# A change to a kernel

A Trainium2 kernel in raw Bass. Each change is traced through the code before it is run; then its result is given, and at the end why.

## The inputs

From the reference program:

~~~python
kernel_name = 'mk_macaron_d1_jaxref_r8_393d83'
_drawn_inputs = setup_inputs
def setup_inputs(seed: int=0):
    np.random.seed(seed)
    _w = jnp.asarray
    def _L0_attn_setup():
        import math
        import jax, jax.numpy as jnp
        import numpy as np
        BATCH, LENGTH, D_MODEL, D_STATE = (8, 256, 128, 64)
        DT_MIN, DT_MAX = (0.001, 0.1)
        key = jax.random.key(seed)
        k1, k2, k3, k4 = jax.random.split(key, 4)
        x = jax.random.normal(k1, (BATCH, LENGTH, D_MODEL), dtype=jnp.float32)
        log_dt = jax.random.uniform(k2, (D_MODEL,), dtype=jnp.float32) * (math.log(DT_MAX) - math.log(DT_MIN)) + math.log(DT_MIN)
        scale = 1.0 / math.sqrt(D_STATE)
        B = jax.random.normal(k3, (D_MODEL, D_STATE), dtype=jnp.float32) * scale
        C = jax.random.normal(k4, (D_MODEL, D_STATE), dtype=jnp.float32) * scale
        D = jnp.ones((D_MODEL,), dtype=jnp.float32)
        return {'x': x, 'log_dt': log_dt, 'B': B, 'C': C, 'D': D}
    _L0_attn_in = _L0_attn_setup()
    def _L0_ffn_setup():
        import jax, jax.numpy as jnp
        import numpy as np
        N_EMBD = 128
        N_EXPERTS = 8
        TOP_K = 2
        B, T = (4, 256)
        key = jax.random.key(seed)
        ks = jax.random.split(key, 8)
        C, E, H = (N_EMBD, N_EXPERTS, 4 * N_EMBD)
        s_in = 1.0 / np.sqrt(C)
        s_hid = 1.0 / np.sqrt(H)
        x = jax.random.normal(ks[0], (B, T, C), dtype=jnp.float32)
        W1 = jax.random.uniform(ks[1], (E, C, H), minval=-s_in, maxval=s_in, dtype=jnp.float32)
        b1 = jax.random.uniform(ks[2], (E, H), minval=-s_in, maxval=s_in, dtype=jnp.float32)
        W2 = jax.random.uniform(ks[3], (E, H, C), minval=-s_hid, maxval=s_hid, dtype=jnp.float32)
        b2 = jax.random.uniform(ks[4], (E, C), minval=-s_hid, maxval=s_hid, dtype=jnp.float32)
        Wg = jax.random.uniform(ks[5], (C, E), minval=-s_in, maxval=s_in, dtype=jnp.float32)
        bg = jax.random.uniform(ks[6], (E,), minval=-s_in, maxval=s_in, dtype=jnp.float32)
        return {'x': x, 'W1': W1, 'b1': b1, 'W2': W2, 'b2': b2, 'Wg': Wg, 'bg': bg}
    _L0_ffn_in = _L0_ffn_setup()
    _d = {'L0_attn_x': _L0_attn_in['x'], 'L0_attn_log_dt': _L0_attn_in['log_dt'], 'L0_attn_B': _L0_attn_in['B'], 'L0_attn_C': _L0_attn_in['C'], 'L0_attn_D': _L0_attn_in['D'], 'L0_ffn_W1': _L0_ffn_in['W1'], 'L0_ffn_b1': _L0_ffn_in['b1'], 'L0_ffn_W2': _L0_ffn_in['W2'], 'L0_ffn_b2': _L0_ffn_in['b2'], 'L0_ffn_Wg': _L0_ffn_in['Wg'], 'L0_ffn_bg': _L0_ffn_in['bg']}
    _x0 = _d['L0_attn_x']
    _d['L0_attn_x'] = jax.random.normal(jax.random.fold_in(jax.random.key(seed), 1), (16, 256, 128), dtype=_x0.dtype)
    del _x0
    return _d
def setup_inputs(seed=0):
    import zlib
    import numpy as np
    out = dict(_drawn_inputs(seed))
    spreads = {'L0_attn_D': (1.0, 0.2)}
    factors = {'L0_attn_log_dt': 64.0,
     'L0_attn_B': 64.0,
     'L0_attn_C': 64.0,
     'L0_ffn_b1': 5.063,
     'L0_ffn_b2': 4.234}
    for name, (base, spread) in spreads.items():
        noise = np.random.default_rng([zlib.crc32(name.encode()), seed]).standard_normal(out[name].shape)
        drawn = base * np.exp(spread * noise) if base else spread * noise
        out[name] = jnp.asarray(drawn.astype(out[name].dtype))
    for name, factor in factors.items():
        out[name] = (out[name] * factor).astype(out[name].dtype)
    return out
~~~

## The kernel

This version passes the check below. Parts that the changes do not touch are left out, as marked.

~~~python
import concourse.bass as bass
from concourse import mybir
from contextlib import ExitStack
P = 128
BATCH, LENGTH, D = 16, 256, 128
N_STATE = 64
E, HID, TOP_K = 8, 512, 2
HC = HID // P
NT = BATCH * LENGTH // P
G = 2
TG = NT // G
# ... lines 12 to 24 stand in the diff
KPAD = LENGTH + P
CB = 32
TC = 16
T_PARTS = D // TC
T_PLACES = T_PARTS - 1
def toeplitz_place(part, g):
    return part if part not in (0, T_PARTS - 1) else (0 if part else (0 if g == 0 else 2))
def conv_blocks(g):
    return [0, 1, 2, 3] if g == 0 else [1, 2, 3, 0]
def run_rounds(eng, base, blocks, straight=False):
    if straight:
        for r in range(ROUNDS):
            blocks(base + r * ROUND, r, r == 0, r == ROUNDS - 1)
        return
    blocks(base, 0, True, False)
    with eng.Fori(1, ROUNDS - 1) as r:
        blocks(r * ROUND + base, r, False, False)
    blocks(base + (ROUNDS - 1) * ROUND, ROUNDS - 1, False, True)
def block_steps(base, end):
    return [(u, base + u) for u in range(NB - (ROUNDS - 1) * ROUND if end else ROUND)]
NORMS = {("router", 0, 0): TG, ("router", 0, 1): TG, ("conv_a", 1, 1): TG // 2, ("conv_b", 1, 1): TG // 2,
         ("router", 1, 0): TG, ("router", 1, 1): TG}
HALVES = {"conv_a": range(TG // 2), "conv_b": range(TG // 2, TG), "router": range(TG)}
# ... lines 48 to 58 stand in the diff
    F32, F16, BF16, I32, U32 = mybir.dt.float32, mybir.dt.float16, mybir.dt.bfloat16, mybir.dt.int32, mybir.dt.uint32
    ALU, ACT, AX = mybir.AluOpType, mybir.ActivationFunctionType, mybir.AxisListType
    RMAX = bass.bass_isa.ReduceOp.max
    with ExitStack() as ctx:
        def sb(name, shape, dt=F32):
            return ctx.enter_context(nc.sbuf_tensor(name, shape, dt))
        def sem(name):
# ... lines 66 to 77 stand in the diff
        b1rows = sb("b1rows", [P, P], F16)
        b2rows = sb("b2rows", [P, D], BF16)
        sel = sb("sel", [P, E * HC], F16)
        sel3 = sb("sel3", [P, E], F16)
# ... lines 82 to 84 left out
        ident16 = sb("ident16", [P, P], F16)
        before16 = sb("before16", [P, P], F16)
        ones16 = sb("ones16", [P, P], F16)
        back16 = sb("back16", [P, P], F16)
# ... lines 89 to 100 stand in the diff
        xnt = between[:, 1536:1536 + 2 * P].rearrange("p (a c) -> p a c", a=2)
        TE = TG * E
        mv = sb("mv", [P, NT, 2])
# ... lines 104 to 106 left out
        xm = sb("xm", [P, 2, D])
# ... lines 108 to 110 left out
        oh = sb("oh", [P, TOP_K, TE], F16)
        ohk = [oh[:, k, :].rearrange("p (t e) -> p t e", e=E) for k in range(TOP_K)]
        chosen = sb("chosen", [P, TOP_K, TE])
        slotf = sb("slotf", [P, TOP_K, TG])
        ohs = sb("ohs", [P, TG, E], F16)
# ... lines 116 to 122 left out
        cnti = sb("cnti", [P, E], I32)
        ends = sb("ends", [P, E])
        slots = sb("slots", [P, LAYERS * G, TOP_K, TG], I32)
        prob = sb("prob", [P, LAYERS * G, TOP_K, TG])
        et1 = between[0:1, 1024:1024 + NB * E].rearrange("p (j e) -> p j e", e=E)
        et2 = sb("et2", [1, NB])
        etab = sb("etab", [1, LAYERS * G * NB], I32)
        prio = sb("prio", [P, E])
# ... lines 131 to 139 stand in the diff
            used[0] += n
            assert used[0] <= T_PLACES * TC * LENGTH
            return tview[:, used[0] - n:used[0]]
        w1st, w2st = scratch(E * HID), scratch(E * HID)
        w1chunk = lambda k: w1st.rearrange("p (e k q) -> p e k q", e=E, k=HC)[:, :, k, :]
        w2chunk = lambda k: w2st.rearrange("p (e k c) -> p e k c", e=E, k=HC)[:, :, k, :]
        w1part = lambda s, k: w1p[s][k].rearrange("p (e q) -> p e q", e=E)
# ... lines 147 to 153 stand in the diff
        kdiag = scratch(P)
        onesf = scratch(P)
        dcol = scratch(1)
        wparts = scratch(5)
        b1f, b2f = scratch(P), scratch(D)
        bank = [ctx.enter_context(nc.psum_tensor(f"bank{i}", [P, 512], F32)) for i in range(8)]
        HB, XB, YB = bank[0:4], bank[4:6], bank[6:8]
        CVB, CBK = HB, YB
        LG = XB[0]
        s_x = sems("s_x", 4)
        s_w1, s_w2, s_b1, s_b2, s_wg, s_s4 = (sem(n) for n in ("s_w1", "s_w2", "s_b1", "s_b2", "s_wg", "s_s4"))
        s_bzero = sem("s_bzero")
        s_zero = sem("s_zero")
        s_zfill = sem("s_zfill")
# ... lines 168 to 174 left out
        s_wready = sem("s_wready")
        s_kin = sem("s_kin")
# ... lines 177 to 183 stand in the diff
        s_kinv = sem("s_kinv")
        s_kinvc = sem("s_kinvc")
# ... lines 186 to 200 left out
        s_route = sem("s_route")
        s_scat = sems("s_scat", SC_SEMS)
        s_xs = sems("s_xs", XS_RING)
        s_xt = sem("s_xt")
        s_xtc = sem("s_xtc")
        s_h = sem("s_h")
        s_relu = sem("s_relu")
        s_hl = sem("s_hl")
# ... lines 209 to 216 stand in the diff
        s_revc = sem("s_revc")
        s_cv = sem("s_cv")
        s_cve = sem("s_cve")
        s_out = sem("s_out")
# ... lines 221 to 226 stand in the diff
            XQ = NT // 4
            sp.dma_start(xa[:, 0:XQ, :], x_t[:, 0:XQ, :]).then_inc(s_x[0], 16)
            sp.dma_start(xa[:, XQ:2 * XQ, :], x_t[:, XQ:2 * XQ, :]).then_inc(s_x[1], 16)
            sp.dma_start(wgs[:, :], wg).then_inc(s_wg, 16)
            sp.dma_start(bgs[:, :], bg.rearrange("(a e) -> a e", a=1).to_broadcast([P, E])).then_inc(s_wg, 16)
            sp.dma_start(xa[:, 2 * XQ:3 * XQ, :], x_t[:, 2 * XQ:3 * XQ, :]).then_inc(s_x[2], 16)
            sp.dma_start(xa[:, 3 * XQ:, :], x_t[:, 3 * XQ:, :]).then_inc(s_x[3], 16)
            sp.dma_start(w1st.rearrange("p (e h) -> p e h", e=E), w1.rearrange("e c h -> c e h")).then_inc(s_w1, 16)
            sp.dma_start(w2st.rearrange("p (j c) -> p j c", c=D),
                         w2.rearrange("e (k p) c -> p (e k) c", k=HC)).then_inc(s_w2, 16)
            def load_toeplitz(channel, count, place, signal):
# ... lines 238 to 264 stand in the diff
                        if toeplitz and start and u == ROUND - 1:
                            sp.wait_ge(s_kst, 16)
                            sp.wait_ge(s_kinvc, 1)
                        if toeplitz and not start and not end:
# ... lines 269 to 288 stand in the diff
            done = [0]
            def link(ins):
                done[0] += 1
# ... lines 292 to 297 stand in the diff
            nc.gpsimd.affine_select(out=ident[:, :], in_=ident[:, :], compare_op=ALU.not_equal, fill=1.0,
                                    base=0, pattern=[[-1, P]], channel_multiplier=1).then_inc(s_const, 1)
            link(nc.gpsimd.memset(ident16[:, :], 0.0))
            nc.gpsimd.affine_select(out=ident16[:, :], in_=ident16[:, :], compare_op=ALU.not_equal, fill=1.0,
                                    base=0, pattern=[[-1, P]], channel_multiplier=1).then_inc(s_const, 1)
# ... lines 303 to 308 stand in the diff
            link(nc.gpsimd.memset(before16[:, :], 1.0))
            nc.gpsimd.affine_select(out=before16[:, :], in_=before16[:, :], compare_op=ALU.is_gt, fill=0.0,
                                    base=0, pattern=[[1, P]], channel_multiplier=-1).then_inc(s_const, 1)
            link(nc.gpsimd.memset(segm[:, :, :], 1.0))
            nc.gpsimd.memset(segm[:, :, 0:1], 0.0).then_inc(s_const, 1)
            nc.gpsimd.iota(prio[:, :], pattern=[[-1, E]], base=E, channel_multiplier=0,
                           allow_small_or_imprecise_dtypes=True).then_inc(s_const, 1)
            nc.gpsimd.iota(tstart[:, :, :], pattern=[[BR, NB], [0, E]], base=0, channel_multiplier=0,
                           allow_small_or_imprecise_dtypes=True).then_inc(s_const, 1)
            nc.gpsimd.iota(nar, pattern=[[1, N_STATE]], base=1, channel_multiplier=0,
                           allow_small_or_imprecise_dtypes=True).then_inc(s_const, 1)
            nc.gpsimd.iota(kramp, pattern=[[1, LENGTH]], base=0, channel_multiplier=0,
# ... lines 321 to 323 left out
            link(nc.gpsimd.affine_select(out=sel[:, :], in_=sel[:, :], compare_op=ALU.not_equal, fill=1.0,
                                         base=0, pattern=[[-1, E * HC]], channel_multiplier=1))
            nc.gpsimd.affine_select(out=sel[:, :], in_=sel[:, :], compare_op=ALU.not_equal, fill=1.0,
                                    base=-32, pattern=[[-1, E * HC]], channel_multiplier=1).then_inc(s_const, 1)
            link(nc.gpsimd.memset(sel3[:, :], 0.0))
            for row in (0, 32, 64):
                ins = nc.gpsimd.affine_select(out=sel3[:, :], in_=sel3[:, :], compare_op=ALU.not_equal, fill=1.0,
                                              base=-row, pattern=[[-1, E]], channel_multiplier=1)
                if row < 64:
                    link(ins)
# ... lines 334 to 394 stand in the diff
            act.dma_start(sbt, s4_b).then_inc(s_s4, 16)
            act.dma_start(sct, s4_c).then_inc(s_s4, 16)
            act.dma_start(dcol, s4_d.rearrange("(d a) -> d a", a=1)).then_inc(s_s4, 16)
# ... lines 398 to 404 stand in the diff
            for row in (0, 32, 64):
                act.dma_start(b2f[row:row + E, :], b2).then_inc(s_b2, 16)
            LOWER, UPPER = range(TG // 2), range(TG // 2, TG)
            def normalise(kind, layer, g, tiles=None):
                def copy(m):
# ... lines 410 to 412 left out
                    nc.scalar.activation(xnt[:, m % 2, :], CBK[m % 2][:, 0:P], ACT.Copy).then_inc(s_xntc, 1)
                gate_tile = lg_of(layer, g) * TG
                tiles = HALVES[kind] if tiles is None else tiles
                for i in tiles:
                    n = norm_base(kind, layer, g) + i - HALVES[kind][0]
# ... lines 418 to 420 left out
                    if kind == "router" and i >= XN_RING:
                        act.wait_ge(s_xnt, gate_tile + i - XN_RING + 1)
                    nc.scalar.activation(xn[:, n % XN_RING, :], xa[:, g * TG + i, :], ACT.Identity,
                                         scale=rstd[:, i:i + 1], bias=nmr[:, i:i + 1]).then_inc(s_xn, 1)
                    if kind == "router" and i > tiles[0]:
                        copy(gate_tile + i - 1)
                if kind == "router":
                    copy(gate_tile + tiles[-1])
            def router_exps(layer, g):
                q = lg_of(layer, g)
# ... lines 431 to 433 left out
                nc.scalar.activation(m2[:, :], mt[:, :], ACT.Exp).then_inc(s_rexp, 1)
            def reversed_copies(g):
# ... lines 436 to 443 stand in the diff
                    nc.scalar.activation(w1part(0, k), w1chunk(k), ACT.Copy,
                                         scale=wsc[:, 2:3]).then_inc(s_wh, 1)
                for k in range(HC):
                    nc.scalar.activation(w2part(0, k), w2chunk(k), ACT.Copy,
                                         scale=wsc[:, 3:4]).then_inc(s_wh, 1)
            def kernel_power(n):
                nc.scalar.activation(kexp[:, bass.ds(n, 1), :].rearrange("p a l -> p (a l)"), kramp, ACT.Exp,
                                     scale=loga[:, bass.ds(n, 1)]).then_inc(s_kexp, 1)
            def experts(layer, g, kernel=False):
                base = lg_of(layer, g) * NB
                def copy_xt(n, v):
                    act.wait_ge(s_xt, n + 1)
                    if not first(n, 2):
                        act.wait_ge(s_h, 2 * n - 2)
                    nc.scalar.activation(xt[:, v % 2, :], XB[v % 2][:, 0:BR].bitcast(F16), ACT.Copy).then_inc(s_xtc, 1)
# ... lines 459 to 463 left out
                        nc.scalar.activation(hh[:, v % 2, j * 512:(j + 1) * 512], HB[2 * (v % 2) + j][:, :],
                                             ACT.Relu).then_inc(s_relu, 1)
# ... lines 466 to 472 stand in the diff
                copy_xt(base, base)
                def blocks(n0, r, start, end):
# ... lines 475 to 481 stand in the diff
                        if powers:
                            kernel_powers(u, 0)
                        relu(n0 + u, v)
                        if powers:
                            kernel_powers(u, 1)
                        if not start or u:
                            output(n0 + u - 1, v - 1)
                run_rounds(act, base, blocks)
                output(base + NB - 1, base + NB - 1)
# ... lines 491 to 493 left out
            act.wait_ge(s_kt, 1)
            nc.scalar.activation(th, dta, ACT.Tanh, scale=0.5).then_inc(s_ac, 1)
            router_exps(0, 0)
            normalise("router", 0, 1, LOWER)
# ... lines 498 to 500 left out
            act.wait_ge(s_kt, 2)
            experts(0, 0, kernel=True)
# ... lines 503 to 514 left out
        def _(dve):
            V = nc.vector
            done = [0]
            def link(ins):
                done[0] += 1
                ins.then_inc(s_chain, 1)
                dve.wait_ge(s_chain, done[0])
            def x_loaded(t):
                if t % (NT // 4) == 0:
                    dve.wait_ge(s_x[t // (NT // 4)], 16)
# ... lines 525 to 553 left out
            def split_tiles(kind, layer, g, tiles=None):
                tiles = HALVES[kind] if tiles is None else tiles
# ... lines 556 to 565 left out
            def route(layer, g, beside=()):
# ... lines 567 to 587 left out
                V.tensor_tensor(ohs[:, :, :], ohk[0], ohk[1], ALU.add).then_inc(s_oh, 1)
# ... lines 589 to 591 left out
                before = CBK[0][:, 0:TE].rearrange("p (t e) -> p t e", e=E)
# ... lines 593 to 603 left out
                dve.wait_ge(s_xl, norm_base("router", layer, g) + TG)
# ... lines 605 to 613 left out
                V.tensor_copy(slots[:, q, :, :], slotf[:, :, :]).then_inc(s_route, 1)
# ... lines 615 to 619 left out
            def weight_maxima(i):
                st, half = (w1st, w2st)[i // 2], E * HID // 2
# ... lines 622 to 630 left out
            def bias_rows():
# ... lines 632 to 637 left out
                V.tensor_tensor(wsc[:, 7:8], wsc[:, 2:3], wsc[:, 3:4], ALU.mult).then_inc(s_kin, 1)
# ... lines 639 to 643 left out
                link(V.tensor_scalar(b2f, b2f, wsc[:, 7:8], None, ALU.mult))
                for rows in (96, 64, 32):
                    if rows < 96:
                        link(V.tensor_tensor(b2f[0:rows, :], b2f[0:rows, :], b2rows[0:rows, :], ALU.subtract))
                    link(V.tensor_copy(b2rows[0:rows, :], b2f[0:rows, :]))
            def weights_low(part, chunk, scale, i, ks):
                for k in ks:
                    dve.wait_ge(s_wh, i * HC + k + 1)
                    V.scalar_tensor_tensor(part(1, k), chunk(k), scale, part(0, k),
                                           ALU.mult, ALU.subtract).then_inc(s_wready, 1)
            def kernel_rates():
                dve.wait_ge(s_const, 17)
                dve.wait_ge(s_ac, 1)
                V.tensor_scalar(dta, nar, dtt, -0.5, ALU.mult, ALU.mult).then_inc(s_kt, 1)
                dve.wait_ge(s_kt, 1)
            def kernel_arguments():
# ... lines 660 to 662 left out
                link(V.tensor_scalar(rden, th, -1.0, 1.0, ALU.mult, ALU.add))
                link(V.reciprocal(kw, rden))
                link(V.scalar_tensor_tensor(rden, th, -4.0, kw, ALU.mult, ALU.mult))
                link(V.tensor_tensor(rden, rden, rn, ALU.mult))
                link(V.tensor_tensor(rden, rden, sbt, ALU.mult))
# ... lines 668 to 682 stand in the diff
                link(V.tensor_scalar(kal.bitcast(I32), kmx.bitcast(I32), EXPONENT, EXPONENT, ALU.bitwise_and, ALU.bitwise_xor))
                link(V.tensor_scalar(kiv.bitcast(I32), kmx.bitcast(I32), EXPONENT, None, ALU.bitwise_and))
                link(V.tensor_scalar(kiv, kiv, 0.5, None, ALU.mult))
                V.tensor_scalar(kdiag, ident[:, :], kiv, None, ALU.mult).then_inc(s_kdiag, 1)
                link(V.tensor_scalar(kpad[:, P:, 0], kacc, kal, None, ALU.mult))
                V.scalar_tensor_tensor(kpad[:, P:, 1], kacc, kal, kpad[:, P:, 0], ALU.mult, ALU.subtract).then_inc(s_kpad, 1)
            def experts(layer, g, kernel=False, beside=None):
                base = lg_of(layer, g) * NB
                def split(n, v):
                    for j in range(2):
                        half = slice(j * 512, (j + 1) * 512)
                        dve.wait_ge(s_relu, 2 * n + j + 1)
                        V.scalar_tensor_tensor(hl[:, v % 2, half], HB[2 * (v % 2) + j][:, :], 0.0, hh[:, v % 2, half],
                                               ALU.max, ALU.subtract).then_inc(s_hl, 1)
                def output(n, v):
                    dve.wait_ge(s_ya, n + 1)
                    y = YB[v % 2][:, :].rearrange("p (a s c) -> p a s c", a=2, s=2)
# ... lines 700 to 712 stand in the diff
                output(base + NB - 1, base + NB - 1)
# ... lines 714 to 726 stand in the diff
                    combine(1, 0, [i - 1])
            BATCH_TILES = 4
            def first_conv_input(i):
                if i == 0:
                    dve.wait_ge(s_kinv, 1)
                    V.tensor_copy(kinv[:, :], CBK[1][:, 0:D]).then_inc(s_kinvc, 1)
                if 1 <= i <= TG:
                    combine(0, 0, [i - 1])
                b, step = divmod(i - 1 - BATCH_TILES, BATCH_TILES)
                if 0 <= b < TG // BATCH_TILES:
# ... lines 737 to 742 left out
                    if step >= 2:
# ... lines 744 to 748 left out
                        for i, c in enumerate(two):
                            ins = V.tensor_scalar(xm[:, i, :], xa[:, c, :], rstd[:, c:c + 1], nmr[:, c:c + 1],
# ... lines 751 to 756 left out
            def old_parts_scattered(groups):
                for k in range(SC_SEMS):
                    dve.wait_ge(s_scat[k], 16 * groups * (TG * TOP_K // SC_SEMS))
# ... lines 760 to 762 left out
            def conv_output(g, order):
                for i in order:
                    cb = conv_blocks(g)[i]
                    n = g * (D // CB) + i
                    dve.wait_ge(s_cv, n + 1)
                    tmp = cvt[:, n % 2, :].rearrange("p (t c) -> p t c", c=CB)
                    scale = kinv[:, cb * CB:(cb + 1) * CB].rearrange("p (a c) -> p a c", a=1).to_broadcast([P, TG, CB])
                    V.tensor_tensor(tmp, CVB[n % 4][:, :].rearrange("p (t c) -> p t c", c=CB), scale, ALU.mult).then_inc(s_cve, 1)
                    dve.wait_ge(s_cve, n + 1)
                    dst = xa[:, g * TG:(g + 1) * TG, cb * CB:(cb + 1) * CB]
                    link(V.tensor_tensor(dst, dst, tmp, ALU.add))
            ALL, LOWER, UPPER, BLOCKS = range(TG), range(TG // 2), range(TG // 2, TG), range(D // CB)
            statistics(0, LOWER, x_loaded)
            deviations(0, LOWER)
# ... lines 777 to 786 left out
            split_tiles("router", 0, 1, LOWER)
# ... lines 788 to 794 left out
            scale_prob(0, 2)
            experts(0, 0, kernel=True)
# ... lines 797 to 813 stand in the diff
            split_tiles("router", 1, 0)
            route(1, 0, beside=(lambda: conv_output(1, [0]), lambda: conv_output(1, [1])))
            conv_output(1, [2, 3])
            for cols in (LOWER, UPPER):
# ... lines 818 to 824 left out
            combine(1, 1, ALL)
        @block.tensor
        def _(pe):
            def mm(o, a, b, start, stop):
                return nc.tensor.matmul(o, lhsT=a, rhs=b, start=start, stop=stop)
            def logits(layer, g):
                q = lg_of(layer, g)
                def product(n):
                    t = n - q * TG
                    pe.wait_ge(s_xntc, n + 1)
                    mm(LG[:, t * E:(t + 1) * E], xnt[:, n % 2, :], wgs[:, :], True, True).then_inc(s_gate, 1)
                if q:
                    pe.wait_ge(s_route, q)
                if layer:
                    pe.wait_ge(s_revc, G * (TG // 2))
                for t in range(TG):
# ... lines 841 to 845 left out
                    nc.tensor.transpose(CBK[n % 2][:, 0:P], xn[:, m % XN_RING, :], ident[:, :]).then_inc(s_xnt, 1)
# ... lines 847 to 858 left out
            def experts(layer, g, prepare_output=None):
                base = lg_of(layer, g) * NB
                pe.wait_ge(s_route, (layer + 1) * G)
                def front(n, v):
                    pe.wait_ge(s_xs[v % XS_RING], (n - v % XS_RING) * (16 // XS_RING) + 16)
# ... lines 864 to 870 left out
                    last.then_inc(s_xt, 1)
                def hidden(n, v, e):
                    pe.wait_ge(s_xtc, n + 1)
                    xh, xl = xt[:, v % 2, 0:BR], xt[:, v % 2, BR:2 * BR]
                    for j in range(2):
# ... lines 876 to 878 left out
                        row = sel[:, bass.ds(e * HC + 2 * j, 2)].rearrange("p (k a) -> p k a", a=1).to_broadcast([P, 2, BR])
# ... lines 880 to 887 left out
                def output(n, v, e):
                    pe.wait_ge(s_hl, 2 * n + 2)
                    if not first(n, 2):
                        pe.wait_ge(s_yc, n - 1)
# ... lines 892 to 898 left out
                    row = b2rows[:, :].rearrange("p (a c) -> p a c", a=1).to_broadcast([P, 2, D])
                    mm(b[:, :, 0, :], sel3[:, bass.ds(e, 1)].to_broadcast([P, P]), row, False, True).then_inc(s_y, 1)
# ... lines 901 to 903 left out
                def blocks(n0, r, start, end):
# ... lines 905 to 907 left out
                    pe.load(er[0:len(steps)], etab[0:1, bass.ds(n0, len(steps))])
                    before = None if start else value(ep)
                    for u, v in steps:
                        if not (end and (u, v) == steps[-1]):
                            front(n0 + u + 1, v + 1)
                        e = value(er[u])
                        hidden(n0 + u, v, e)
                        if prepare_output and start and u == 1:
                            prepare_output()
                        if not start or u:
                            output(n0 + u - 1, v - 1, before)
                        before = e
                run_rounds(pe, base, blocks)
                output(base + NB - 1, base + NB - 1, value(er[len(block_steps(base, True)) - 1]))
            def reverse(g):
                pe.wait_ge(s_yc, G * NB)
                for i in range(TG // 2):
# ... lines 925 to 928 left out
                    else:
                        kind = "conv_a" if 2 * i < TG // 2 else "conv_b"
# ... lines 931 to 938 stand in the diff
                    cb = conv_blocks(g)[i]
                    n = g * (D // CB) + i
# ... lines 941 to 943 left out
                    for c in range(CB):
                        d = cb * CB + c
                        part = d // TC
                        if d == 0 and g == 0:
                            pe.wait_ge(s_toep, 16 * (ROUNDS - 2) * ROUND)
                        if d == D - TC and g == 0:
# ... lines 950 to 952 left out
                        at = toeplitz_place(part, g) * TC + d % TC
# ... lines 954 to 956 left out
                        xh, xl = xhl[:, a:z, 0, d], xhl[:, a:z, 1, d]
                        xh0, xl0 = xhl[:, a:z:2, 0, d], xhl[:, a:z:2, 1, d]
                        o, o1 = b[:, :, c], b[:, 1::2, c]
                        mm(o, th0, xh, True, False)
                        mm(o, th0, xl, False, False)
# ... lines 962 to 973 left out
            def kernel_scales():
                pe.wait_ge(s_kdiag, 1)
                pe.wait_ge(s_yc, NB)
                mm(CBK[1][:, 0:D], onesf, kdiag, True, True).then_inc(s_kinv, 1)
# ... lines 978 to 993 left out
def kernel(**inputs):
# ... lines 995 to 1008 left out
~~~

## The check

Each version is built for the chip and then run in the instruction-level simulator with its race detector on. The run must end, and the outputs must be finite and agree with the reference within bounds. A version can fail by a data race, a semaphore race, a deadlock, NaN or inf, wrong values, a read of memory that it has not written, or a refusal by the build. The simulator fills memory that was never written with NaN and refuses most reads of bytes that still belong to an earlier tile. The race detector takes semaphore waits and drains, with what follows from them, as order. Queue order serves between TensorE's matmuls and transposes, except in the row-tile case below; on another engine it does not order a compute instruction's write after an earlier compute instruction's read, whatever the distance. It also counts as data races, when nothing orders them, two engines on one PSUM bank and 32-partition quadrant, reads included; two matmuls from different row tiles of one tiling mode into one bank and quadrant; and two Pool instructions in which different Q7 cores both read or both write the same 16 partitions, the cores being counted from each operand's start partition. A wait on an engine's compute instruction covers its earlier compute instructions. Most reads of SBUF or PSUM bytes last written under another tensor's name are refused, padding included.

## Change 1, to the kernel above

~~~diff
--- before.py
+++ after.py
@@ -12,13 +12,13 @@
 BR = 2 * P
 ROUND = 4
 NB = (TG * P * TOP_K - E) // BR + E
+ROW = 2 * D + 2
 ROUNDS = -(-NB // ROUND)
 STATES_PER_BLOCK = N_STATE // ((ROUNDS - 2) * ROUND)
 LAYERS = 2
 EPS = 1e-5
 LOG_FLOOR = -23.025850929940457
 XS_RING, YS_RING, XN_RING, YG_RING = 4, 2, 4, 4
-KSUM = 8
 TINY = 1e-15
 SC_SEMS = 8
 EXPONENT = 0x7F800000
@@ -48,11 +48,6 @@
 def norm_base(kind, layer, g):
     keys = list(NORMS)
     return sum(NORMS[k] for k in keys[:keys.index((kind, layer, g))])
-def gather_ring(q):
-    return 2 * YG_RING if q % G == G - 1 else YG_RING
-def gather_count(q, t):
-    r = t % gather_ring(q)
-    return t // gather_ring(q) + 1 + sum(TG // gather_ring(p) for p in range(q) if r < gather_ring(p))
 def first(n, count):
     return isinstance(n, int) and n < count
 def macaron_kernel(nc, x, log_dt, s4_b, s4_c, s4_d, w1, b1, w2, b2, wg, bg, out):
@@ -66,12 +61,14 @@
             return ctx.enter_context(nc.semaphore(name))
         def sems(name, n):
             return [sem(f"{name}{i}") for i in range(n)]
-        slot_x = [nc.dram_tensor(f"slot_x{g}", [NB * BR, 2 * D], F16, kind="Internal").ap() for g in range(G)]
-        slot_y = [[nc.dram_tensor(f"slot_y{l}{g}", [NB * BR, D], F32, kind="Internal").ap()
+        slot_x = [nc.dram_tensor(f"slot_x{g}", [NB * BR, ROW], F16, kind="Internal").ap() for g in range(G)]
+        pair_y = [[nc.dram_tensor(f"pair_y{l}{g}", [1 + TOP_K * TG * P, D], F32, kind="Internal").ap()
                    for g in range(G)] for l in range(LAYERS)]
         kern_d = nc.dram_tensor("kern_d", [P, 2 * KPAD], F16, kind="Internal").ap()
         xa = sb("xa", [P, NT, D])
-        xhl = sb("xhl", [P, NT, 2, D], F16)
+        xrow = sb("xrow", [P, NT, ROW], F16)
+        xparts = xrow[:, :, 0:2 * D]
+        xhl = xparts.rearrange("p t (s c) -> p t s c", s=2)
         w1p = [[sb(f"w1p{s}{k}", [P, E * P], F16) for k in range(HC)] for s in range(2)]
         w2p = [sb(f"w2p{k}", [P, E * 2 * D], F16) for k in range(HC)]
         toep = sb("toep", [P, T_PLACES * TC, 2 * LENGTH], F16)
@@ -89,12 +86,14 @@
         kinv = sb("kinv", [P, D])
         wsc = sb("wsc", [P, 8])
         wmax = sb("wmax", [P, 2])
-        xs = sb("xs", [P, XS_RING, 2, 2 * D], F16)
+        xs = sb("xs", [P, XS_RING, 2, ROW], F16)
         xt = sb("xt", [P, 2, 2 * BR], F16)
         hsplit = sb("hsplit", [P, 4, HC * BR], F16)
         hh, hl = hsplit[:, 0:2, :], hsplit[:, 2:4, :]
         ysb = sb("ysb", [P, YS_RING, 2, D])
         yg = sb("yg", [P, YG_RING, TOP_K, D])
+        ids = sb("ids", [P, TOP_K, TG], I32)
+        zid = sb("zid", [P, ROW - 2 * D], F16)
         between = hsplit[:, :, :].rearrange("p a b -> p (a b)").bitcast(F32)
         cvt = between[:, 0:1024].rearrange("p (a b) -> p a b", a=2)
         xn = between[:, 1024:1024 + XN_RING * D].rearrange("p (a c) -> p a c", a=XN_RING)
@@ -131,9 +130,7 @@
         segm = sb("segm", [P, E, TG], F16)
         one8 = sb("one8", [P, E])
         tstart = sb("tstart", [1, NB, E], F16)
-        ygs = [yg[:, r, :, :] for r in range(YG_RING)] + \
-              [xs[:, r, :, :].rearrange("p a c -> p (a c)").bitcast(F32).rearrange("p (k c) -> p k c", k=TOP_K) for r in range(XS_RING)]
-        zero16 = xt[:, 0, 0:2 * D]
+        zero16 = xt[:, 0, 0:ROW]
         tview = toep[:, :, :].rearrange("p a b -> p (a b)").bitcast(F32)
         used = [0]
         def scratch(n):
@@ -147,7 +144,7 @@
         w2part = lambda s, k: w2p[k].rearrange("p (e s c) -> p e s c", e=E, s=2)[:, :, s, :]
         kramp = scratch(LENGTH)
         kexp = scratch(N_STATE * LENGTH).rearrange("p (n l) -> p n l", n=N_STATE)
-        kacc, kaccp = scratch(LENGTH), scratch(LENGTH)
+        kacc = scratch(LENGTH)
         kpad = scratch(KPAD).bitcast(F16).rearrange("p (k s) -> p k s", s=2)
         nar, dta, loga, th, rden, rn, kw, sbt, sct = (scratch(N_STATE) for _ in range(9))
         ldt, dtt, kmx, kal, kiv = (scratch(1) for _ in range(5))
@@ -177,7 +174,6 @@
         s_kt = sem("s_kt")
         s_kexp = sem("s_kexp")
         s_kacc = sem("s_kacc")
-        s_kaccp = sem("s_kaccp")
         s_kpad = sem("s_kpad")
         s_kst = sem("s_kst")
         s_kdiag = sem("s_kdiag")
@@ -209,8 +205,8 @@
         s_y = sem("s_y")
         s_ya = sem("s_ya")
         s_yc = sem("s_yc")
-        s_yst = sems("s_yst", YS_RING)
-        s_yg = [sems(f"s_yg{k}", 2 * YG_RING) for k in range(TOP_K)]
+        s_yst = [sems(f"s_yst{a}", YS_RING) for a in range(2)]
+        s_yg = sems("s_yg", YG_RING)
         s_part = sem("s_part")
         s_comb = sem("s_comb")
         s_rev = sem("s_rev")
@@ -221,6 +217,17 @@
         x_t = x.rearrange("b (h p) c -> p (b h) c", p=P)
         out_t = out.rearrange("b (h p) c -> p (b h) c", p=P)
         lg_of = lambda layer, g: layer * G + g
+        def outputs_of_tile(eng, layer, g, t):
+            q = lg_of(layer, g)
+            if t == 0:
+                for a in range(2):
+                    for r in range(YS_RING):
+                        eng.wait_ge(s_yst[a][r], 16 * len([n for n in range((q + 1) * NB) if n % YS_RING == r]))
+            n = q * TG + t
+            if n >= YG_RING:
+                eng.wait_ge(s_comb, n - YG_RING + 1)
+            rows = pair_y[layer][g][1:, :].rearrange("(k t p) c -> p t k c", k=TOP_K, p=P)[:, t, :, :]
+            eng.dma_start(yg[:, n % YG_RING, :, :], rows).then_inc(s_yg[n % YG_RING], 16)
         block = ctx.enter_context(nc.Block())
         @block.sync
         def _(sp):
@@ -238,27 +245,20 @@
                 src = bass.AP(kern_d.tensor, 2, [[2, P], [2 * KPAD, P], [1, 2 * LENGTH]])
                 sp.dma_start(toep[:, bass.ds(place, count), :], src[:, bass.ds(channel, count), :]).then_inc(signal, 16)
             TD = T_PLACES * TC // ((ROUNDS - 2) * ROUND)
-            STORE_LAG = ROUND
             def expert_io(layer, g, toeplitz=False):
                 base = lg_of(layer, g) * NB
                 for k in range(SC_SEMS):
                     sp.wait_ge(s_scat[k], 16 * (lg_of(layer, g) + 1) * (TG * TOP_K // SC_SEMS))
-                def rows_of(scratch, n, base=base):
-                    return scratch[bass.ds((n - base) * BR, BR), :].rearrange("(a p) c -> p a c", p=P)
                 def load(n, v):
                     if not first(n, XS_RING):
                         sp.wait_ge(s_xt, n - (XS_RING - 1))
-                    sp.dma_start(xs[:, v % XS_RING, :, :], rows_of(slot_x[g], n)).then_inc(s_xs[v % XS_RING], 16)
-                def store(n, v, g=g, base=base):
-                    sp.wait_ge(s_yc, n + 1)
-                    sp.dma_start(rows_of(slot_y[layer][g], n, base), ysb[:, v % YS_RING, :, :]).then_inc(s_yst[v % YS_RING], 16)
+                        for a in range(2):
+                            sp.wait_ge(s_yst[a][v % YS_RING], (n - v % YS_RING) * (16 // YS_RING) - (XS_RING // YS_RING - 1) * 16)
+                    rows = slot_x[g][bass.ds((n - base) * BR, BR), :].rearrange("(a p) c -> p a c", p=P)
+                    sp.dma_start(xs[:, v % XS_RING, :, :], rows).then_inc(s_xs[v % XS_RING], 16)
                 def blocks(n0, r, start, end):
                     for u, v in block_steps(base, end):
                         load(n0 + u, v)
-                        if not start:
-                            store(n0 + u - STORE_LAG, v)
-                        elif g:
-                            store(n0 + u - STORE_LAG, v, g - 1, base - NB)
                         if toeplitz and start and u == 2:
                             sp.wait_ge(s_kpad, 1)
                             sp.dma_start(kern_d, kpad.rearrange("p k s -> p (k s)")).then_inc(s_kst, 16)
@@ -269,20 +269,33 @@
                             c = (r - 1) * (ROUND * TD) + u * TD
                             load_toeplitz(c, TD, c, s_toep)
                 run_rounds(sp, base, blocks)
-                if g == G - 1:
-                    for n in range(base + NB - STORE_LAG, base + NB):
-                        store(n, n)
+            def load_outputs(layer, tiles):
+                for t in tiles:
+                    outputs_of_tile(sp, layer, G - 1, t)
             expert_io(0, 0)
             expert_io(0, 1, toeplitz=True)
+            sp.wait_ge(s_zero, 2)
+            sp.wait_ge(s_xt, G * NB)
+            for g in range(G):
+                sp.dma_start(slot_x[g].rearrange("(t p) c -> p t c", p=P)[:, :, 2 * D:],
+                             zid[:, :].rearrange("p (a c) -> p a c", a=1).to_broadcast([P, 2 * NB, ROW - 2 * D])).then_inc(s_zfill, 16)
+            load_outputs(0, range(TG // 2))
             sp.wait_ge(s_cv, 1)
             load_toeplitz(D - TC, TC, 0, s_tlast)
+            load_outputs(0, range(TG // 2, TG))
             sp.wait_ge(s_cv, D // CB + 1)
             load_toeplitz(0, TC, 2 * TC, s_tagain)
             for g in range(G):
                 expert_io(1, g)
-            for t in range(NT):
+            for t in range(TG):
                 sp.wait_ge(s_comb, NT + t + 1)
                 sp.dma_start(out_t[:, t, :], xa[:, t, :]).then_inc(s_out, 16)
+            for t in range(TG + 2):
+                if t < TG:
+                    load_outputs(1, [t])
+                if t >= 2:
+                    sp.wait_ge(s_comb, NT + TG + t - 1)
+                    sp.dma_start(out_t[:, TG + t - 2, :], xa[:, TG + t - 2, :]).then_inc(s_out, 16)
             sp.wait_ge(s_out, 16 * NT)
         @block.gpsimd
         def _(pool):
@@ -292,6 +305,7 @@
                 ins.then_inc(s_id, 1)
                 pool.wait_ge(s_id, done[0])
             nc.gpsimd.memset(zero16, 0.0).then_inc(s_zero, 1)
+            nc.gpsimd.memset(zid[:, :], 0.0).then_inc(s_zero, 1)
             nc.gpsimd.memset(b1f, 0.0).then_inc(s_bzero, 1)
             nc.gpsimd.memset(b2f, 0.0).then_inc(s_bzero, 1)
             link(nc.gpsimd.memset(ident[:, :], 0.0))
@@ -303,6 +317,7 @@
             link(nc.gpsimd.memset(back16[:, :], 0.0))
             nc.gpsimd.affine_select(out=back16[:, :], in_=back16[:, :], compare_op=ALU.not_equal, fill=1.0,
                                     base=1 - P, pattern=[[1, P]], channel_multiplier=1).then_inc(s_const, 1)
+            nc.gpsimd.iota(ids[:, :, :], pattern=[[TG * P, TOP_K], [P, TG]], base=1, channel_multiplier=1).then_inc(s_zero, 1)
             nc.gpsimd.memset(ones16[:, :], 1.0).then_inc(s_const, 1)
             nc.gpsimd.memset(onesf, 1.0).then_inc(s_const, 1)
             nc.gpsimd.memset(one8[:, :], 1.0).then_inc(s_const, 1)
@@ -334,61 +349,50 @@
             ins.then_inc(s_const, 1)
             nc.gpsimd.memset(b1rows[:, :], 0.0).then_inc(s_const, 1)
             nc.gpsimd.memset(b2rows[:, :], 0.0).then_inc(s_const, 1)
-            def scatter(layer, g):
+            HALF = TG // 2
+            def scatter(layer, g, order):
                 q = lg_of(layer, g)
-                pool.wait_ge(s_route, q + 1)
-                for t in range(TG):
-                    if q == 0 and t == 2:
+                for i in order:
+                    k, t = divmod(i, TG)
+                    if i == 0:
+                        pool.wait_ge(s_route, q + 1)
+                        pool.wait_ge(s_zfill, 16 * G * (layer + 1))
+                    if i % HALF == 0:
+                        rows = xrow[:, g * TG + t:g * TG + t + HALF, 2 * D:].bitcast(I32)
+                        link(nc.gpsimd.tensor_copy(rows, ids[:, k, t:t + HALF].rearrange("p (t a) -> p t a", a=1)))
+                    if q == 0 and i == 4:
                         pool.wait_ge(s_wmax, 1)
                         nc.gpsimd.partition_all_reduce(wmax[:, :], wsc[:, 0:2], P, RMAX).then_inc(s_wall, 1)
-                    for k in range(TOP_K):
-                        i = t * TOP_K + k
-                        uses = q * (TG * TOP_K // SC_SEMS) + i // SC_SEMS
-                        if uses:
-                            pool.wait_ge(s_scat[i % SC_SEMS], 16 * uses)
-                        pool.indirect_dma_start(
-                            out=slot_x[g],
-                            out_offset=bass.IndirectOffsetOnAxis(ap=slots[:, q, k, t:t + 1].bitcast(U32), axis=0),
-                            in_=xhl[:, g * TG + t, :, :].rearrange("p s c -> p (s c)"), in_offset=None).then_inc(s_scat[i % SC_SEMS], 16)
-            def kernel_sum():
-                pool.wait_ge(s_kt, 2)
-                acc = kexp[:, N_STATE // 2:N_STATE // 2 + KSUM, :]
-                for n in range(N_STATE // 2, N_STATE, KSUM):
-                    pool.wait_ge(s_kexp, 2 * (n - N_STATE // 2 + KSUM))
-                    states = kexp[:, n:n + KSUM, :]
-                    weights = kw[:, n:n + KSUM].rearrange("p (n a) -> p n a", a=1).to_broadcast([P, KSUM, LENGTH])
-                    link(nc.gpsimd.tensor_tensor(states, states, weights, ALU.mult))
-                    if n > N_STATE // 2:
-                        link(nc.gpsimd.tensor_tensor(acc, acc, states, ALU.add))
-                half = KSUM // 2
-                while half > 1:
-                    link(nc.gpsimd.tensor_tensor(acc[:, 0:half, :], acc[:, 0:half, :], acc[:, half:2 * half, :], ALU.add))
-                    half //= 2
-                nc.gpsimd.tensor_tensor(kaccp, acc[:, 0, :], acc[:, 1, :], ALU.add).then_inc(s_kaccp, 1)
-            def gather(layer, g):
-                q = lg_of(layer, g)
-                for u in range(YS_RING):
-                    pool.wait_ge(s_yst[u], 16 * len([n for n in range((q + 1) * NB) if n % YS_RING == u]))
-                for t in range(TG):
-                    ring = gather_ring(q)
-                    before = q * TG + max(t - ring + 1, 0)
-                    if before:
-                        pool.wait_ge(s_comb, before)
-                    for k in range(TOP_K):
-                        pool.indirect_dma_start(
-                            out=ygs[t % ring][:, k, :], out_offset=None, in_=slot_y[layer][g],
-                            in_offset=bass.IndirectOffsetOnAxis(ap=slots[:, q, k, t:t + 1].bitcast(U32), axis=0),
-                        ).then_inc(s_yg[k][t % ring], 16)
-            pool.wait_ge(s_zfill, 16 * G)
-            scatter(0, 0)
-            scatter(0, 1)
-            kernel_sum()
-            gather(0, 0)
-            gather(0, 1)
-            scatter(1, 0)
-            scatter(1, 1)
-            gather(1, 0)
-            gather(1, 1)
+                    uses = q * (TG * TOP_K // SC_SEMS) + i // SC_SEMS
+                    if uses:
+                        pool.wait_ge(s_scat[i % SC_SEMS], 16 * uses)
+                    pool.indirect_dma_start(
+                        out=slot_x[g],
+                        out_offset=bass.IndirectOffsetOnAxis(ap=slots[:, q, k, t:t + 1].bitcast(U32), axis=0),
+                        in_=xrow[:, g * TG + t, :], in_offset=None).then_inc(s_scat[i % SC_SEMS], 16)
+            def scatter_outputs(layer, g, i):
+                n = lg_of(layer, g) * NB + i
+                pool.wait_ge(s_yc, n + 1)
+                for a in range(2):
+                    row = xs[:, n % XS_RING, a, 2 * D:].bitcast(U32)
+                    pool.indirect_dma_start(
+                        out=pair_y[layer][g], out_offset=bass.IndirectOffsetOnAxis(ap=row, axis=0),
+                        in_=ysb[:, n % YS_RING, a, :], in_offset=None).then_inc(s_yst[a][n % YS_RING], 16)
+            pool.wait_ge(s_zero, 3)
+            scatter(0, 0, range(TG * TOP_K))
+            for layer in range(LAYERS):
+                if layer:
+                    scatter(1, 0, range(TG * TOP_K))
+                done_dmas = 0
+                for i in range(NB):
+                    upto = min(TG * TOP_K, 8 + 3 * i // 2)
+                    scatter(layer, 1, range(done_dmas, upto))
+                    done_dmas = upto
+                    scatter_outputs(layer, 0, i)
+                for i in range(NB):
+                    if i < TG:
+                        outputs_of_tile(pool, layer, 0, i)
+                    scatter_outputs(layer, 1, i)
         @block.scalar
         def _(act):
             act.dma_start(ldt, log_dt.rearrange("(d a) -> d a", a=1)).then_inc(s_s4, 16)
@@ -398,7 +402,7 @@
             act.wait_ge(s_zero, 1)
             for g in range(G):
                 act.dma_start(slot_x[g].rearrange("(t p) c -> p t c", p=P),
-                              zero16.rearrange("p (a c) -> p a c", a=1).to_broadcast([P, 2 * NB, 2 * D])).then_inc(s_zfill, 16)
+                              zero16.rearrange("p (a c) -> p a c", a=1).to_broadcast([P, 2 * NB, ROW])).then_inc(s_zfill, 16)
             act.wait_ge(s_bzero, 2)
             for row in (0, 32):
                 act.dma_start(b1f[row:row + E * HC, :], b1.rearrange("e (k q) -> (e k) q", k=HC)).then_inc(s_b1, 16)
@@ -436,8 +440,8 @@
                 for i in range(TG // 2):
                     n = g * (TG // 2) + i
                     act.wait_ge(s_rev, n + 1)
-                    nc.scalar.activation(xhl[:, 2 * n:2 * n + 2, :, :].rearrange("p t s c -> p (t s c)"),
-                                         CBK[n % 2][:, :], ACT.Copy).then_inc(s_revc, 1)
+                    nc.scalar.activation(xparts[:, 2 * n:2 * n + 2, :],
+                                         CBK[n % 2][:, :].rearrange("p (t r) -> p t r", t=2), ACT.Copy).then_inc(s_revc, 1)
             def weights_high():
                 act.wait_ge(s_kin, 1)
                 for k in range(HC):
@@ -466,7 +470,8 @@
                 def output(n, v):
                     act.wait_ge(s_y, n + 1)
                     if not first(n, YS_RING):
-                        act.wait_ge(s_yst[v % YS_RING], (n - v % YS_RING) * (16 // YS_RING))
+                        for a in range(2):
+                            act.wait_ge(s_yst[a][v % YS_RING], (n - v % YS_RING) * (16 // YS_RING))
                     nc.scalar.activation(ysb[:, v % YS_RING, :, :],
                                          YB[v % 2][:, :].rearrange("p (a s c) -> p a s c", a=2, s=2)[:, :, 0, :],
                                          ACT.Copy).then_inc(s_ya, 1)
@@ -475,7 +480,7 @@
                     powers = kernel and not start and not end
                     def kernel_powers(u, part):
                         for i in range(STATES_PER_BLOCK // 2):
-                            kernel_power(((r - 1) * ROUND + u) * (STATES_PER_BLOCK // 2) + i + part * (N_STATE // 2))
+                            kernel_power(((r - 1) * ROUND + u) * STATES_PER_BLOCK + part * (STATES_PER_BLOCK // 2) + i)
                     for u, v in block_steps(base, end):
                         if not (end and (u, v) == block_steps(base, end)[-1]):
                             copy_xt(n0 + u + 1, v + 1)
@@ -668,15 +673,13 @@
                 V.tensor_tensor(kw, rden, sct, ALU.mult).then_inc(s_kt, 1)
                 V.memset(kacc, 0.0).then_inc(s_kacc, 1)
                 dve.wait_ge(s_kt, 2)
-            def kernel_sum(n, i):
-                dve.wait_ge(s_kexp, 2 * (n - i) + i + 1)
+            def kernel_sum(n):
+                dve.wait_ge(s_kexp, n + 1)
                 dve.wait_ge(s_kacc, n + 1)
                 V.scalar_tensor_tensor(kacc, kexp[:, bass.ds(n, 1), :].rearrange("p a l -> p (a l)"),
                                        kw[:, bass.ds(n, 1)], kacc, ALU.mult, ALU.add).then_inc(s_kacc, 1)
             def kernel_rows():
-                dve.wait_ge(s_kacc, N_STATE // 2 + 1)
-                dve.wait_ge(s_kaccp, 1)
-                link(V.tensor_tensor(kacc, kacc, kaccp, ALU.add))
+                dve.wait_ge(s_kacc, N_STATE + 1)
                 link(V.tensor_tensor(kacc[:, 0:1], kacc[:, 0:1], dcol, ALU.add))
                 link(V.tensor_reduce(kmx, kacc, AX.X, ALU.max, apply_absolute_value=True))
                 link(V.tensor_scalar(kmx, kmx, 1e-30, None, ALU.max))
@@ -700,13 +703,16 @@
                     place = ysb[:, v % YS_RING, :, :]
                     V.tensor_tensor(place, y[:, :, 1, :], place, ALU.add).then_inc(s_yc, 1)
                 def blocks(n0, r, start, end):
+                    def sums(u, part):
+                        if kernel and not start and not end:
+                            for i in range(STATES_PER_BLOCK // 2):
+                                kernel_sum(((r - 1) * ROUND + u) * STATES_PER_BLOCK + part * (STATES_PER_BLOCK // 2) + i)
                     for u, v in block_steps(base, end):
+                        sums(u, 0)
                         split(n0 + u, v)
                         if not start or u:
                             output(n0 + u - 1, v - 1)
-                        if kernel and not start and not end:
-                            for i in range(STATES_PER_BLOCK // 2):
-                                kernel_sum(((r - 1) * ROUND + u) * (STATES_PER_BLOCK // 2) + i, i)
+                        sums(u, 1)
                         if beside:
                             beside(r * ROUND + u)
                 run_rounds(dve, base, blocks, straight=beside is not None)
@@ -714,13 +720,12 @@
             def combine(layer, g, tiles):
                 q = lg_of(layer, g)
                 for t in tiles:
-                    n, r = q * TG + t, t % gather_ring(q)
+                    n, r = q * TG + t, t % YG_RING
                     tile = xa[:, g * TG + t, :]
-                    dve.wait_ge(s_yg[0][r], gather_count(q, t) * 16)
-                    V.scalar_tensor_tensor(tile, ygs[r][:, 0, :], prob[:, q, 0, t:t + 1], tile, ALU.mult, ALU.add).then_inc(s_part, 1)
-                    dve.wait_ge(s_yg[1][r], gather_count(q, t) * 16)
+                    dve.wait_ge(s_yg[r], (n // YG_RING + 1) * 16)
+                    V.scalar_tensor_tensor(tile, yg[:, r, 0, :], prob[:, q, 0, t:t + 1], tile, ALU.mult, ALU.add).then_inc(s_part, 1)
                     dve.wait_ge(s_part, n + 1)
-                    V.scalar_tensor_tensor(tile, ygs[r][:, 1, :], prob[:, q, 1, t:t + 1], tile, ALU.mult, ALU.add).then_inc(s_comb, 1)
+                    V.scalar_tensor_tensor(tile, yg[:, r, 1, :], prob[:, q, 1, t:t + 1], tile, ALU.mult, ALU.add).then_inc(s_comb, 1)
                 dve.wait_ge(s_comb, n + 1)
             def combine_beside(i):
                 if 1 <= i <= TG:
@@ -797,17 +802,17 @@
             kernel_rows()
             experts(0, 1, beside=first_conv_input)
             old_parts_scattered(G)
-            for b in range(3):
-                combine(0, 1, LOWER[3 * b:3 * b + 3])
-                conv_output(0, [b])
+            combine(0, 1, LOWER)
             statistics(1, LOWER)
             deviations(1, LOWER)
-            conv_output(0, [3])
+            conv_output(0, [0])
             split_tiles("conv_a", 1, 1)
             combine(0, 1, UPPER)
             statistics(1, UPPER)
             deviations(1, UPPER)
+            conv_output(0, [1, 2])
             split_tiles("conv_b", 1, 1)
+            conv_output(0, [3])
             for cols in (LOWER, UPPER):
                 statistics(0, cols)
                 deviations(0, cols)
@@ -931,8 +936,7 @@
                         pe.wait_ge(s_xl, norm_base(kind, 1, g) + 2 * i - HALVES[kind][0] + 2)
                     if n >= 2:
                         pe.wait_ge(s_revc, n - 1)
-                    mm(CBK[n % 2][:, :], back16[:, :], xhl[:, t:t + 2, :, :].rearrange("p t s c -> p (t s c)"),
-                       True, True).then_inc(s_rev, 1)
+                    mm(CBK[n % 2][:, :].rearrange("p (t r) -> p t r", t=2), back16[:, :], xparts[:, t:t + 2, :], True, True).then_inc(s_rev, 1)
                 pe.wait_ge(s_revc, (g + 1) * (TG // 2))
             def conv(g, order):
                 for i in order:
~~~

### Trace

1. Diff in order.
- Constants: ROW = 258, KSUM and the gather_ring helpers gone.
- DRAM: slot_x rows become 258 wide; slot_y becomes pair_y with 4097 rows.
- SBUF: xhl becomes a view of xrow; xs widened; ids and zid added; ygs and kaccp removed.
- Semaphores: s_yst is [a][ring], s_yg has 4, s_kaccp removed.
- New outputs_of_tile.
- SP: stores removed, load waits s_yst, ids re-zeroed in slot_x, pair_y loads.
- Pool: ids iota, scatter k-major, scatter_outputs replaces gather, kernel_sum gone.
- ACT: fill width, reversed copy view, both s_yst halves, power order.
- DVE: sums take all 64 states, combine, conv_output order.
- PE: reverse operand view.

2. Sizes: TG=16, BR=256, NB=(4096-8)//256+8=23, ROUNDS=6, STATES_PER_BLOCK=4. SBUF grows by 128 (xrow) + 32 (xs) + 128 (ids) + 4 (zid) bytes plus padding, about 300. The total cannot be formed, because many allocations are left out.

3. Views. The id starts at byte 516·t+512, a multiple of 4, so the I32 bitcast is aligned. `xparts[:, t:t+2, :]` is [P,2,256], and the bank view is [P,2,256], 512 fp32, one bank. ACT's copy has the same shape on both sides. The front's transposes of xs are left out.

4. Is the id column rewritten under a DMA still reading it? At i=16 `link(nc.gpsimd.tensor_copy(rows, ...))` rewrites tiles 0..7 for k=1. Scatters 0..7 read them; i=8..15 each waited `s_scat[i % SC_SEMS]` at 16·(4q+1), so they are complete. At i=24 tiles 8..15 are rewritten, and i=16..23 waited for scatters 8..15. For q=2, i=8, the last readers were scatters 24..31 of q=0, waited by q=1's first eight. Closed. Chunks for g=1: upto is 8, 9, 11, ..., and 32 at i=16, so every i is issued once.

5. Who writes ids and zid? s_zero is 1 after zero16, 2 after zid, 3 after the iota. Pool waits 3 before any copy; SP waits 2 before reading zid. The iota uses s_zero, so s_const counts hold. Ids run 1..4096, exact in fp32.

6. slot_x id refill. ACT's two fills give s_zfill=32; layer 0 waits 32. SP waits `s_xt` ≥ 46, so all layer-0 loads of slot_x have landed, then adds 32; scatter(1,0) waits 64. Layer 0 cannot meet a later increment, because SP's fill needs all layer-0 blocks. Padding rows therefore carry id 0 in both layers.

7. xs reuse. scatter_outputs(n) reads its id from xs slot n%4. Load n waits s_yst at (n-r)·8-16: n=4 gives 16 (store 0), n=27 gives 26·8-16=192, twelve... odd stores 1..23 number 12, which is right. Pool's read follows s_yc n+1, behind ACT, PE and s_xs. ysb: ACT waits both halves at (n-r)·8, n=2 giving 16. Two stores on one s_yst cannot be in flight together, since n+2 needs ACT's wait for n.

8. Deadlock in layer 0. scatter(0,1) starts before scatter_outputs(0,0,0) and needs s_route 2, as PE's experts do. SP's expert_io(0,1) needs s_scat=128, met at Pool's i=16, which needs s_yc 16 from earlier trips; SP's loads for g=0 are already issued. In the second loop Pool at i waits s_comb i-3, made at DVE step i-3. DVE step i needs tile i-1, issued after scatter_outputs of i-2, whose s_yc comes at DVE step i-1. No cycle. Load n+1 needs store n-3, already computed at PE step n.

9. yg counts. Each tile is one DMA, waited at (n//4+1)·16; the next on that ring waits s_comb n-3. The first load waits s_yst for 12 and 11 stores (q=0), 23 and 23 (q=1), both halves. Rows `(k t p)` match id = 1+2048k+128t+p. Final SP loop: load t waits s_comb 48+t-3; the output of tile t-2 waits 48+t-1. Tiles 14 and 15 leave at t=16 and 17.

10. Kernel sum. Powers run 0..63 in order; DVE waits s_kexp n+1 and s_kacc n+1, ending at 65, which is N_STATE+1. DVE's `sums(u, 0)` before split needs ACT's copy_xt(n+1), which needs PE's front and hidden n-1, not DVE's split n. No cycle. Dropping kaccp removes its reader and its wait together.

11. SP between the layers: load_outputs for tiles 0..7 needs s_comb up to 20, given by combine(0,1,LOWER). Tiles 8..15 come after s_cv 1 and the s_tlast load. DVE reaches conv_output(0,[0]) after LOWER only, so nothing circles. The older DVE order waited for all four conv blocks before conv_a was split, so PE's conv(0) does not need conv_a; the later waits are looser. cvt and xn regions remain separate.

12. Is pair_y written twice without order? Padding rows all go to row 0. The a=0 and a=1 DMAs of one block, and those of neighbouring blocks, are unordered, and 5888-4096=1792 rows are padding, so row 0 is written repeatedly. The Trainium skill's DMA page says that a repeated index keeps one writer's data; row 0 is never read, since loads begin at `pair_y[layer][g][1:, :]`. Values are safe. Whether the detector counts it depends on how it records an indirect destination. The passing kernel held eight unordered indirect writes on slot_x, so whole-tensor recording is excluded; row-exact recording would report row 0. The printed lines do not settle this.

13. Weighing: all synchronisation, counts and data placement close. The riskiest new access is the shared row 0, closed for values by the `[1:, :]` read but open for a row-exact detector; the SBUF growth is a smaller risk. The forecast is a pass by a narrow margin, with a data race as the alternative.

Verdict before the run: it passes the check (chance of passing: 58 in 100).

### Result

The version failed with a data race.

~~~text
RaceCondition: Single-core race (core 0)
WRITE(pair_y00) without proper synchronization with prior op WRITE(pair_y00) that updates s_yst00 to 32, but this WRITE only waited on s_yst00 >= 16. Both are SDMA packets (numbered per (queue, engine) ring, over the whole run, in the order their producers registered them): prior is packets on SWDGE queue 0 (qPoolDynamic) engines 8,9,10,11,12,13,14,15 (#47 on engine 0); current is packets on SWDGE queue 0 (qPoolDynamic) engines 0,1,2,3,4,5,6,7,8,9,10,11,12,13,14,15 (#48 on engine 0): the two DMAs spray these bytes over their engines differently (or the simulator does not know which engine move [cut]
Prior Instruction I-963 :  PL DMACopy out=[dt.float32@pair_y00_set:[[128, 4097], [1, 128]]] in=[dt.float32@ysb_set:[[512, 128], [1, 128]], dt.uint32@xs_set+644:[[1032, 128], [1, 1]], R[Pool_last_index_961]] queue=qPoolDynamic mode=Copy oob_is_err=True cce_op=AluOpType.bypass single_packet=False ant_dge_precooked=False  update:S[s_yst00]+=16
Current Instruction I-966 :  PL DMACopy out=[dt.float32@pair_y00_set:[[128, 4097], [1, 128]]] in=[dt.float32@ysb_set+128:[[512, 128], [1, 128]], dt.uint32@xs_set+773:[[1032, 128], [1, 1]], R[Pool_last_index_964]] queue=qPoolDynamic mode=Copy oob_is_err=True cce_op=AluOpType.bypass single_packet=False ant_dge_precooked=False  update:S[s_yst10]+=16
~~~

## Trying a fix

Step 12 found this fault. I-963 and I-966 are the `a=0` and `a=1` stores of block 2: `s_yst00` reaches 32, but only 16 was awaited. Both hold padding rows addressed to row 0 of pair_y00. Every padding slot needs its own spill row; the message is cut.

~~~diff
--- before.py
+++ after.py
@@ -63,5 +63,6 @@
             return [sem(f"{name}{i}") for i in range(n)]
         slot_x = [nc.dram_tensor(f"slot_x{g}", [NB * BR, ROW], F16, kind="Internal").ap() for g in range(G)]
-        pair_y = [[nc.dram_tensor(f"pair_y{l}{g}", [1 + TOP_K * TG * P, D], F32, kind="Internal").ap()
+        pad_d = nc.dram_tensor("pad_d", [NB * BR, ROW - 2 * D], F16, kind="Internal").ap()
+        pair_y = [[nc.dram_tensor(f"pair_y{l}{g}", [1 + TOP_K * TG * P + NB * BR, D], F32, kind="Internal").ap()
                    for g in range(G)] for l in range(LAYERS)]
         kern_d = nc.dram_tensor("kern_d", [P, 2 * KPAD], F16, kind="Internal").ap()
@@ -94,5 +95,4 @@
         yg = sb("yg", [P, YG_RING, TOP_K, D])
         ids = sb("ids", [P, TOP_K, TG], I32)
-        zid = sb("zid", [P, ROW - 2 * D], F16)
         between = hsplit[:, :, :].rearrange("p a b -> p (a b)").bitcast(F32)
         cvt = between[:, 0:1024].rearrange("p (a b) -> p a b", a=2)
@@ -154,4 +154,5 @@
         wparts = scratch(5)
         b1f, b2f = scratch(P), scratch(D)
+        pads = scratch(2 * NB)
         bank = [ctx.enter_context(nc.psum_tensor(f"bank{i}", [P, 512], F32)) for i in range(8)]
         HB, XB, YB = bank[0:4], bank[4:6], bank[6:8]
@@ -227,5 +228,5 @@
             if n >= YG_RING:
                 eng.wait_ge(s_comb, n - YG_RING + 1)
-            rows = pair_y[layer][g][1:, :].rearrange("(k t p) c -> p t k c", k=TOP_K, p=P)[:, t, :, :]
+            rows = pair_y[layer][g][1:1 + TOP_K * TG * P, :].rearrange("(k t p) c -> p t k c", k=TOP_K, p=P)[:, t, :, :]
             eng.dma_start(yg[:, n % YG_RING, :, :], rows).then_inc(s_yg[n % YG_RING], 16)
         block = ctx.enter_context(nc.Block())
@@ -273,11 +274,18 @@
                 for t in tiles:
                     outputs_of_tile(sp, layer, G - 1, t)
+            def fill_pads():
+                for g in range(G):
+                    sp.dma_start(slot_x[g].rearrange("(t p) c -> p t c", p=P)[:, :, 2 * D:],
+                                 pad_d.rearrange("(t p) c -> p t c", p=P)).then_inc(s_zfill, 16)
+            sp.wait_ge(s_zero, 2)
+            sp.wait_ge(s_zfill, 16 * G)
+            sp.dma_start(pad_d.rearrange("(t p) c -> p t c", p=P),
+                         pads.bitcast(F16).rearrange("p (t c) -> p t c", c=ROW - 2 * D)).then_inc(s_zfill, 16)
+            sp.wait_ge(s_zfill, 16 * (G + 1))
+            fill_pads()
             expert_io(0, 0)
             expert_io(0, 1, toeplitz=True)
-            sp.wait_ge(s_zero, 2)
             sp.wait_ge(s_xt, G * NB)
-            for g in range(G):
-                sp.dma_start(slot_x[g].rearrange("(t p) c -> p t c", p=P)[:, :, 2 * D:],
-                             zid[:, :].rearrange("p (a c) -> p a c", a=1).to_broadcast([P, 2 * NB, ROW - 2 * D])).then_inc(s_zfill, 16)
+            fill_pads()
             load_outputs(0, range(TG // 2))
             sp.wait_ge(s_cv, 1)
@@ -306,5 +314,5 @@
                 pool.wait_ge(s_id, done[0])
             nc.gpsimd.memset(zero16, 0.0).then_inc(s_zero, 1)
-            nc.gpsimd.memset(zid[:, :], 0.0).then_inc(s_zero, 1)
+            nc.gpsimd.iota(pads.bitcast(I32), pattern=[[P, 2 * NB]], base=1 + TOP_K * TG * P, channel_multiplier=1).then_inc(s_zero, 1)
             nc.gpsimd.memset(b1f, 0.0).then_inc(s_bzero, 1)
             nc.gpsimd.memset(b2f, 0.0).then_inc(s_bzero, 1)
@@ -357,5 +365,5 @@
                     if i == 0:
                         pool.wait_ge(s_route, q + 1)
-                        pool.wait_ge(s_zfill, 16 * G * (layer + 1))
+                        pool.wait_ge(s_zfill, 16 * (G * (layer + 2) + 1))
                     if i % HALF == 0:
                         rows = xrow[:, g * TG + t:g * TG + t + HALF, 2 * D:].bitcast(I32)
~~~

Padding slot s now carries id 4097+s, at most 9984 of 9985 rows, so no two stores name one row. `s_zfill` runs 32, 48, 80, 112; Pool waits for 80 and 112. `pads` takes 46 words of the scratch that `kaccp` left, and its store lands before any Toeplitz load. Small copies into the id column and a later race that this one hid remain as risks, but a pass is more likely. Chance of passing: 70 in 100.

The patched version stopped with an error in the simulator.

~~~text
RuntimeError: Attempt to update semaphore #170 s_yg0 but it's being used by a software dma
~~~

### A second try, on top of the first

The first fault is gone; another that it hid now shows. The simulator refuses an update of `s_yg0` because a software DMA uses it. Both issuers come from `outputs_of_tile`: Pool, whose DMAs are software-generated, loads group 0, and SP, whose DMAs are hardware-generated, loads group 1 through `load_outputs`. Both signal `s_yg[n % YG_RING]`, and the change's shared helper set this off. Step 9 recounts these counts but not their issuers. A repair needs one semaphore set per group. TG is 16, a multiple of 4, so the slot is the same and tile t of a layer is the group's (layer·16+t)//4+1-th use of it. Both load and `combine` must change. Of the other printed counters, `s_yst` and `s_scat` belong to Pool alone; ACT and SP, both hardware, share `s_zfill`.

~~~diff
--- before.py
+++ after.py
@@ -208,5 +208,5 @@
         s_yc = sem("s_yc")
         s_yst = [sems(f"s_yst{a}", YS_RING) for a in range(2)]
-        s_yg = sems("s_yg", YG_RING)
+        s_yg = [sems(f"s_yg{g}", YG_RING) for g in range(G)]
         s_part = sem("s_part")
         s_comb = sem("s_comb")
@@ -229,5 +229,5 @@
                 eng.wait_ge(s_comb, n - YG_RING + 1)
             rows = pair_y[layer][g][1:1 + TOP_K * TG * P, :].rearrange("(k t p) c -> p t k c", k=TOP_K, p=P)[:, t, :, :]
-            eng.dma_start(yg[:, n % YG_RING, :, :], rows).then_inc(s_yg[n % YG_RING], 16)
+            eng.dma_start(yg[:, n % YG_RING, :, :], rows).then_inc(s_yg[g][n % YG_RING], 16)
         block = ctx.enter_context(nc.Block())
         @block.sync
@@ -731,5 +731,5 @@
                     n, r = q * TG + t, t % YG_RING
                     tile = xa[:, g * TG + t, :]
-                    dve.wait_ge(s_yg[r], (n // YG_RING + 1) * 16)
+                    dve.wait_ge(s_yg[g][r], ((layer * TG + t) // YG_RING + 1) * 16)
                     V.scalar_tensor_tensor(tile, yg[:, r, 0, :], prob[:, q, 0, t:t + 1], tile, ALU.mult, ALU.add).then_inc(s_part, 1)
                     dve.wait_ge(s_part, n + 1)
~~~

Each set now has one issuer. In layer 0 either group's waits run 16 to 64, in layer 1 80 to 128; `s_comb` still protects the buffer slots across the handover, since it counts both groups. Four more semaphores stay below the sixteen gather semaphores of the passing kernel. The run had already reached an SP or Pool load of tiles, so what remains is a fault in the later convolution or in layer 1. Chance of passing: 80 in 100.

The patched version passed the check.

The runs bear out that distinct rows remove the race and that one signal set per group removes the refusal; neither was on a chip. The padding-id hunks ran once without the semaphore hunks, and that run stopped at `s_yg0`; the semaphore hunks were never run alone. The patch cures both faults and adds no order between block stores. `pair_y` grows to 9985 rows, SP gains an early id fill, and row 0 goes unused. The printed code shows no other place to mend.

## Why change 1 failed

Two writes to the same memory that nothing orders are a data race, and the check makes no exception for bytes that nobody reads. Before the change SP stored each block to its own rows of `slot_y`, padding included, so no two stores met. Only the checker objects to row 0: the loads begin past it.

The second rule is the simulator's: a semaphore that a software DMA increments may not be updated by a hardware-generated one. The Trainium skill's DMA page puts GpSimd's DMAs in the first kind and those of SP and ACT in the second. Before the change Pool issued every gather.

The trace in hindsight. Step 12 found the place and misjudged it. It let "Values are safe" and the unread row carry the forecast. It left the detector's recording as unsettled, yet it had itself excluded whole-tensor recording by the unordered scatters into `slot_x`, and row-exact recording meets row 0. Step 6 already held the fact: "Padding rows therefore carry id 0 in both layers". Step 13's "all synchronisation" closing contradicts step 12.

The skill's sentence on repeated indices concerns one DMA. It does not order two, and step 12 used it across DMAs.

The trace named no second fault. Step 9 counted the loads of both groups on one `s_yg` and never asked who issues them, although `outputs_of_tile(sp, layer, G - 1, t)` and `outputs_of_tile(pool, layer, 0, i)` both stand in the diff. Its waits held as numbers, and the patched version needed the set split. The recounted numbers in steps 4, 7 and 8 hold, including 16 at n = 4 and 192 at n = 27.

To carry over. When a scatter sends all padding rows to one dummy row, check whether two such DMAs can be in flight together. The checker counts the shared write even though nothing reads it. When a helper takes the issuing engine as an argument, check that no semaphore it signals is shared between Pool's DMAs and those of SP or ACT.
